# A change to a kernel

A Trainium2 kernel in raw Bass for eight cores. Each change is traced through the code before it is run; then its result is given, and at the end why.

## The inputs

The reference program's inputs, by name, type and shape, before any split over the cores:

~~~text
L0_attn_a_x: float32 [8, 2048, 1024]
L0_attn_a_W_in: float32 [1024, 4096]
L0_attn_a_conv_w: float32 [2048, 1, 4]
L0_attn_a_W_x: float32 [2048, 32]
L0_attn_a_W_dt: float32 [16, 2048]
L0_attn_a_b_dt: float32 [2048]
L0_attn_a_W_Bp: float32 [16, 2048]
L0_attn_a_D_param: float32 [2048]
L0_attn_a_W_out: float32 [2048, 1024]
L0_attn_b_W: float32 [2048, 1024]
L0_ffn_w_gate: int32 [3072, 1024]
L0_ffn_w_up: int32 [3072, 1024]
L0_ffn_w_down: int32 [1024, 3072]
~~~

## The kernel

This version passes the check below. Parts that the changes do not touch are left out, as marked.

~~~python
import math
import numpy as np
import ml_dtypes
import concourse.bass as bass
import concourse.mybir as mybir
from concourse.bass_utils import run_bass_kernel_spmd
F32 = mybir.dt.float32
BF16 = mybir.dt.bfloat16
I32 = mybir.dt.int32
AF = mybir.ActivationFunctionType
ALU = mybir.AluOpType
AX = mybir.AxisListType
P = 128
D = 1024
ND = 8
DI = 2048
NCI = 16
L = 2048
NT = 16
H = 3072
NH = 24
TCM = 512
NKM = L // TCM
NPAIR = NKM * 8
TCF = 512
NKF = L // TCF
EPS = 1e-5
BASE = 16512
TH_MIN = 1.0 - 2.0 * math.exp(-1e-4)
TH_MAX = 1.0 - 2.0 / math.e
def blocks(view, off, step, n, inner):
    return bass.AP(view.tensor, view.offset + off,
                   [list(view.ap[0]), [step, n], [1, inner]])
def build_nc():
    nc = bass.Bass("TRN2", target_bir_lowering=False)
    x_ext = nc.dram_tensor("x", [L, D], F32, kind="ExternalInput")
    w_in = nc.dram_tensor("w_in", [16 * P, 2048], F32, kind="ExternalInput")
    conv_wt = nc.dram_tensor("conv_wt", [P, 64], F32, kind="ExternalInput")
# ... lines 39 to 44 left out
    wgu_i = nc.dram_tensor("wgu_i", [H, 2048], I32, kind="ExternalInput")
    wd_i = nc.dram_tensor("wd_i", [H, D], I32, kind="ExternalInput")
    ident_e = nc.dram_tensor("ident", [P, P], BF16, kind="ExternalInput")
    mask_e = nc.dram_tensor("mask", [P, P], F32, kind="ExternalInput")
    out_ext = nc.dram_tensor("out", [L, D], F32, kind="ExternalOutput")
    xs1 = nc.dram_tensor("xs1", [L, D], F32)
    xs2 = nc.dram_tensor("xs2", [L, D], F32)
    xs3 = nc.dram_tensor("xs3", [L, D], F32)
    wgu_c = nc.dram_tensor("wgu_c", [H, 2048], BF16)
    wd_c = nc.dram_tensor("wd_c", [H, D], BF16)
    def sb(name, off, cols, dt, rows=P):
        return nc.alloc_sbuf_tensor_at(name, [rows, cols], dt, offset=off)
    ident = sb("ident_s", BASE, 128, BF16)
    mask = sb("mask_s", BASE + 256, 128, F32)
    convw = sb("convw", BASE + 768, 64, F32)
    dpar = sb("dpar", BASE + 1024, 16, F32)
    carry = sb("carry", BASE + 1088, 16, F32)
    eps = sb("eps", BASE + 1152, 4, F32)
# ... lines 63 to 65 left out
    bns = sb("bns", BASE + 1632, 24, F32)
    fmv = sb("fmv", BASE + 1728, 8, F32)
    fsd = sb("fsd", BASE + 1760, 8, F32)
    frstd = sb("frstd", BASE + 1792, 8, F32)
    fnmr = sb("fnmr", BASE + 1824, 8, F32)
# ... lines 71 to 79 left out
    F0 = BASE + 2560
    win = sb("win", F0, 32768, BF16)
    wout = sb("wout", F0 + 65536, 16384, BF16)
    xnt = [sb(f"xnt{i}", F0 + 98304 + i * 8192, 4096, BF16) for i in range(2)]
# ... lines 84 to 89 left out
    sz = [sb(f"sz{i}", F0 + 176192 + i * 2048, 1024, BF16) for i in range(2)]
    xnb = [sb(f"xnb{i}", F0 + 180288 + i * 2048, 1024, BF16) for i in range(2)]
    wx = sb("wx", F0 + 184384, NCI * 48, BF16)
    xp = sb("xp", F0 + 185920, 512, BF16, rows=48)
    wdb = sb("wdb", F0 + 186944, 2048, BF16, rows=48)
    xt = [sb(f"xt{i}", F0 + 191040 + i * 4096, 1024, F32) for i in range(4)]
# ... lines 96 to 123 stand in the diff
    d_mst = [S(f"d_mst{i}") for i in range(4)]
    d_wgc, d_wdc = S("d_wgc"), S("d_wdc")
    d_wgu = [S(f"d_wgu{i}") for i in range(8)]
    d_wd = [S(f"d_wd{i}") for i in range(8)]
    d_xr = [S(f"d_xr{i}") for i in range(3)]
    d_fst = [S(f"d_fst{i}") for i in range(3)]
# ... lines 130 to 133 left out
    m_tr, m_xcmm, m_cv, m_zmm = S("m_tr"), S("m_xcmm"), S("m_cv"), S("m_zmm")
    m_xp, m_db, m_wo = S("m_xp"), S("m_db"), S("m_wo")
    m_sd, m_xcev, m_u, m_sz, m_th, m_a = (S("m_sd"), S("m_xcev"), S("m_u"), S("m_sz"),
                                          S("m_th"), S("m_a"))
    m_init, m_wincast, m_mv, m_xn, m_xnt = (S("m_init"), S("m_wincast"), S("m_mv"), S("m_xn"),
                                            S("m_xnt"))
    m_xpe, m_ub, m_clip, m_scan, m_y, m_res = (S("m_xpe"), S("m_ub"), S("m_clip"), S("m_scan"),
                                               S("m_y"), S("m_res"))
    m_diag, m_g = S("m_diag"), S("m_g")
    f_mv, f_sd, f_xn, f_tr, f_xnt = S("f_mv"), S("f_sd"), S("f_xn"), S("f_tr"), S("f_xnt")
    f_umm, f_silu, f_h = S("f_umm"), S("f_silu"), S("f_h")
    f_dn, f_res = S("f_dn"), S("f_res")
    a_mv, a_sd, a_st, a_xn, a_tr, a_xnt = (S("a_mv"), S("a_sd"), S("a_st"), S("a_xn"),
                                           S("a_tr"), S("a_xnt"))
    a_kmm, a_vmm, a_kev, a_vev = S("a_kmm"), S("a_vmm"), S("a_kev"), S("a_vev")
# ... lines 149 to 160 stand in the diff
    stores = {}
    n_st = [0, 0, 0]
    for r, key in enumerate(ring):
# ... lines 164 to 166 left out
    def tile_of(f, c, tt):
        return (f * NKF + c) * 4 + tt
    def stored(f, c):
        out = {}
        for cc in range(c + 1):
            for tt in range(4):
# ... lines 173 to 180 stand in the diff
            if n >= 8:
                e.wait_ge(d_wgu[n % 8], 16 * (n // 8))
            e.dma_start(wgu[hi][:], wgu_c[hi * P:(hi + 1) * P, :]).then_inc(d_wgu[n % 8], 16)
        def load_down(f, hi):
            n = f * NH + hi
            if n >= 8:
                e.wait_ge(d_wd[n % 8], 16 * (n // 8))
            e.dma_start(wd[hi][:], wd_c[hi * P:(hi + 1) * P, :]).then_inc(d_wd[n % 8], 16)
        def load_x(f, kind, c, tt):
            r = ring_at[(f, kind, c, tt)]
# ... lines 191 to 204 stand in the diff
                load_x(f, "res", c, tt)
        def load_a(t):
            if t >= 3:
                e.wait_ge(a_xn, t - 2)
            e.dma_start(ar[t % 3][:], xs2[t * P:(t + 1) * P, :]).then_inc(d_ar[t % 3], 16)
        def load_core(q):
# ... lines 211 to 247 stand in the diff
            for tt in range(4):
                t = 4 * k + tt
                e.wait_ge(m_res, t + 1)
                e.dma_start(xs1[t * P:(t + 1) * P, :], xt[tt][:]).then_inc(d_mst[tt], 16)
# ... lines 252 to 267 stand in the diff
            load_x(0, "res", 3, tt)
        e.wait_ge(f_h, 4 * NH)
# ... lines 270 to 287 left out
        for hi in range(8):
# ... lines 289 to 292 left out
        for hi in range(8, NH):
            load_gate_up(1, hi)
        e.wait_ge(a_av, NT)
        for hi in range(NH):
# ... lines 297 to 303 left out
    def pe_program(e):
        def m_transpose(j, tt):
# ... lines 306 to 312 stand in the diff
                e.wait_ge(m_sz, 8 * (j - 1))
            for dj in range(ND):
                i = e.transpose(tb[4 + tt % 2][:, dj * P:(dj + 1) * P],
                                xnb[tt % 2][:, dj * P:(dj + 1) * P], ident[:])
            i.then_inc(m_tr, 1)
        def in_proj(k, slab, bank):
            for half in range(2):
                for dj in range(ND):
                    col = slab * 2048 + dj * 256 + half * P
# ... lines 322 to 325 left out
        def xc_pair(n):
            k, p = divmod(n, 8)
            if p == 0:
                e.wait_ge(m_xnt, 4 * k + 4)
                if k >= 2:
                    e.wait_ge(m_res, 4 * (k - 2) + 3)
            if k == 0:
                e.wait_ge(m_wincast, p + 1)
            if n >= 1:
                e.wait_ge(m_xcev, n)
            in_proj(k, p, 0).then_inc(m_xcmm, 1)
        def z_pair(n):
            k, p = divmod(n, 8)
            if k == 0:
                e.wait_ge(d_wz[p], 16)
            if n >= 1:
                e.wait_ge(m_sz, n)
            else:
                e.wait_ge(m_xnt, 8)
            in_proj(k, 8 + p, 4).then_inc(m_zmm, 1)
        def conv(n):
            k, p = divmod(n, 8)
            e.wait_ge(m_diag, n + 1)
            e.wait_ge(m_xcev, n + 1)
            if n >= 1:
                e.wait_ge(m_u, n)
            if p == 0 and k >= 2:
                e.wait_ge(m_res, 4 * (k - 2) + 4)
            for half in range(2):
                for hl in range(2):
                    for j in range(4):
                        col = ((half * 2 + hl) * 4 + j) * P
# ... lines 358 to 361 left out
        def x_proj(k):
            e.wait_ge(m_u, 8 * k + 8)
            if k == 0:
                e.wait_ge(d_wx, 16)
            else:
                e.wait_ge(m_th, 16 * k)
# ... lines 368 to 372 left out
        def dt_b(n, half):
            k, p = divmod(n, 8)
            ci = 2 * p + half
            if ci == 0:
                e.wait_ge(m_xpe, k + 1)
                if k == 0:
                    e.wait_ge(d_wdb, 32)
            if 2 * n + half:
                e.wait_ge(m_th, 2 * n + half)
                e.wait_ge(m_ub, 2 * n + half)
            e.matmul(psb[6], wdb[0:17, ci * P:(ci + 1) * P], xp[0:17, :], start=True, stop=True)
            e.matmul(psb[7], wdb[32:48, ci * P:(ci + 1) * P], xp[32:48, :],
                     start=True, stop=True).then_inc(m_db, 1)
        def out_proj(k, tt, c0, c1):
            t = 4 * k + tt
# ... lines 388 to 397 stand in the diff
                    e.wait_ge(m_res, t - 2)
            for ci in range(c0, c1):
                if tt == 0 and ci % 2 == 0:
                    e.wait_ge(m_g, 8 * k + ci // 2 + 1)
                for half in range(2):
                    i = e.matmul(psb[2 * (tt % 2) + half],
                                 yb[:, ci * TCM + tt * P:ci * TCM + (tt + 1) * P],
                                 wout[:, ci * D + half * 512:ci * D + (half + 1) * 512],
# ... lines 406 to 411 stand in the diff
            xc_pair(p)
            if p >= 1:
                conv(p - 1)
            if p == 6:
                m_transpose(1, 0)
                m_transpose(1, 1)
# ... lines 418 to 451 stand in the diff
                                    fxn[tt % 2][:, dj * P:(dj + 1) * P], ident[:])
                i.then_inc(f_tr, 1)
        def a_transpose(g):
            for t in (2 * g, 2 * g + 1):
# ... lines 456 to 458 left out
                else:
                    e.wait_ge(f_h, 4 * NH)
                for dj in range(ND):
                    i = e.transpose(tb[t % 2][:, dj * P:(dj + 1) * P],
                                    axn[t % 2][:, dj * P:(dj + 1) * P], ident[:])
                i.then_inc(a_tr, 1)
# ... lines 465 to 490 stand in the diff
                        e.wait_ge(f_res, t - 1)
                    elif c == NKF - 1:
                        e.wait_ge(f_res, tile_of(f, c, 0))
                    for hi in range(NH):
                        if tt == 0:
                            e.wait_ge(f_h, q0 + hi + 1)
                            if c == 0:
                                n = f * NH + hi
# ... lines 499 to 505 stand in the diff
                    if f == 0 and c == 3 and tt >= 1:
                        a_transpose(tt - 1)
# ... lines 508 to 539 left out
        def attention():
# ... lines 541 to 549 left out
            for it in range(NT + 2):
# ... lines 551 to 568 left out
                if 1 <= it <= NT:
                    q = it - 1
                    e.wait_ge(a_exp, q + 1)
                    for g in range((q + 8) // 8):
                        if q >= 1 and g == 0:
                            e.wait_ge(a_ptev, ptg[q - 1] + 1)
                        if g == 1:
# ... lines 576 to 582 stand in the diff
                                            probs[q % 2][:, ci * P:(ci + 1) * P], ident[:])
# ... lines 584 to 590 stand in the diff
                    if it >= 9:
                        e.wait_ge(a_ptev, ptg[it])
                    for dj in range(ND):
                        i = e.transpose(tb[7][:, dj * P:(dj + 1) * P],
                                        fxn[tt % 2][:, dj * P:(dj + 1) * P], ident[:])
                    i.then_inc(f_tr, 1)
                if it >= 2:
# ... lines 598 to 601 left out
                    for half in range(2):
                        for ci in range(q + 1):
                            i = e.matmul(psb[4 + half], probt[q % 2][:, ci * P:(ci + 1) * P],
# ... lines 605 to 621 stand in the diff
                e.wait_ge(m_cv, n - 1)
                e.wait_ge(m_diag, n)
            e.copy(blocks(xcr[n % 2][:], 4, 520, 2, TCM), ps_s[:, 0:1024]).then_inc(m_xcev, 1)
        def u_out(n):
# ... lines 626 to 631 left out
            e.activation(u[:, 2 * p * TCM:2 * (p + 1) * TCM], ps_s[:, 1024:2048], AF.Silu
                         ).then_inc(m_u, 1)
        def th_out(n, half):
# ... lines 635 to 639 left out
            e.activation(th[n % 2][:, half * TCM:(half + 1) * TCM], psb[6], AF.Tanh, scale=0.5
                         ).then_inc(m_th, 1)
        def z_out(n):
# ... lines 643 to 645 left out
            e.activation(sz[n % 2][:], ps_s[:, 2048:3072], AF.Silu).then_inc(m_sz, 1)
        def decay(n):
# ... lines 648 to 657 stand in the diff
        for p in range(8):
            xc_out(p)
# ... lines 660 to 664 left out
        for n in range(NPAIR):
            k, p = divmod(n, 8)
            if k + 1 < NKM and p >= 2:
                u_out(n + 6)
            th_out(n, 0)
# ... lines 670 to 684 stand in the diff
            e.wait_ge(a_mv, g + 1)
            e.activation(asd[:, 2 * g:2 * g + 2], blocks(amv[:], 4 * g + 1, 2, 2, 1), AF.Sqrt,
                         bias=eps[:, 0:1]).then_inc(a_sd, 1)
        def store(f, c, tt):
            r = ring_at[(f, "res", c, tt)]
            t = c * 4 + tt
            e.wait_ge(f_res, tile_of(f, c, tt) + 1)
            dst = xs2 if f == 0 else out_ext
# ... lines 693 to 708 stand in the diff
                        a_sqrt(tt)
                    store(f, c, tt)
        def attention():
            for c in range(NKF):
                if 1 <= c <= 2:
                    a_sqrt(2 * c + 3)
                for j in range(8):
# ... lines 716 to 718 left out
                    e.copy(vt[:, tt * 1024 + half * 512:tt * 1024 + (half + 1) * 512],
                           psb[2 + b % 6]).then_inc(a_vev, 1)
                    if c <= 1 and j == 1:
                        a_sqrt(2 * c + 4)
            for it in range(NT + 2):
                if it < NT:
# ... lines 725 to 729 left out
                        e.wait_ge(a_ptr, ptg[q - 1])
                    e.activation(probs[q % 2][:, 0:width], ps_s[:, sbase:sbase + width], AF.Exp,
# ... lines 732 to 738 stand in the diff
                    q = it - 1
                    e.wait_ge(d_cr[q % 9], 16 * (q // 9 + 1))
                    e.activation(cr[q % 9][:], cr[q % 9][:], AF.Identity, bias=anmr[:, q:q + 1],
                                 scale=aonepr[:, q:q + 1]).then_inc(a_xpn, 1)
                if it >= 2:
# ... lines 744 to 751 stand in the diff
    def dve_program(e):
        def mean_var(tiles, outs):
            for j in range(2):
                for half in range(2):
                    e.bn_stats(bns[:, j * 12 + half * 6:j * 12 + half * 6 + 6],
                               tiles[j][:, half * 512:(half + 1) * 512])
            e.drain()
# ... lines 759 to 774 stand in the diff
            if n >= 2:
                e.wait_ge(m_tr, n - 1)
            e.tensor_scalar(xnb[tt % 2][:], xt[tt][:], frstd[:, tt:tt + 1], fnmr[:, tt:tt + 1],
                            op0=ALU.mult, op1=ALU.add).then_inc(m_xn, 1)
        def m_evac(j, tt):
            e.wait_ge(m_tr, 4 * j + tt + 1)
            e.tensor_copy(blocks(xnt[j % 2][:], tt * P, TCM, ND, P), tb[4 + tt % 2]
                          ).then_inc(m_xnt, 1)
        def w_cast(g):
            e.wait_ge(d_win[g % 4], 16 * (g // 4 + 1))
            e.tensor_copy(win[:, g * 2048:(g + 1) * 2048], win_stage[g % 4][:]
                          ).then_inc(m_wincast, 1)
        def xp_out(k):
            e.wait_ge(m_xp, k + 1)
            e.tensor_copy(xp[0:16, :], psb[6][0:16, :])
            e.tensor_copy(xp[32:48, :], psb[6][32:48, :]).then_inc(m_xpe, 1)
        def ub_out(n, half):
# ... lines 792 to 794 left out
            if half == 0:
                e.wait_ge(m_u, n + 1)
                if n >= 2:
                    e.wait_ge(m_g, n - 1)
            e.tensor_mul(ub[n % 2][:, half * TCM:(half + 1) * TCM],
                         u[:, ci * TCM:(ci + 1) * TCM], psb[7]).then_inc(m_ub, 1)
        def clip(n):
            e.wait_ge(m_th, 2 * n + 2)
            e.tensor_scalar(th[n % 2][:], th[n % 2][:], TH_MIN, TH_MAX, op0=ALU.max, op1=ALU.min
                            ).then_inc(m_clip, 1)
        def scan(n):
# ... lines 806 to 809 left out
            e.drain()
# ... lines 811 to 816 left out
            e.drain()
# ... lines 818 to 824 left out
        def m_residual(k, tt):
            t = 4 * k + tt
            e.wait_ge(d_x[tt], 16 * X_RES[k])
            e.wait_ge(m_wo, t + 1)
            for half in range(2):
# ... lines 830 to 835 stand in the diff
                e.wait_ge(d_xr[r % 3], 16 * (r // 3 + 1))
            mean_var([xr[r % 3] for r in rs],
                     [fmv[:, 2 * tt:2 * tt + 2] for tt in (2 * gi, 2 * gi + 1)]).then_inc(f_mv, 1)
        def inv_sd(mv, sdt, rs, nm, c0, n):
            e.reciprocal(rs[:, c0:c0 + n], sdt[:, c0:c0 + n])
            e.drain()
# ... lines 842 to 853 stand in the diff
                e.tensor_scalar(fxn[j][:], xr[r % 3][:], frstd[:, tt:tt + 1], fnmr[:, tt:tt + 1],
                                op0=ALU.mult, op1=ALU.add).then_inc(f_xn, 1)
# ... lines 856 to 862 stand in the diff
            ts = (2 * g, 2 * g + 1)
            for t in ts:
                e.wait_ge(d_ar[t % 3], 16 * (t // 3 + 1))
            mean_var([ar[t % 3] for t in ts], [amv[:, 2 * t:2 * t + 2] for t in ts]
                     ).then_inc(a_mv, 1)
        def a_norm(g):
            e.wait_ge(a_sd, g + 1)
            inv_sd(amv, asd, arstd, anmr, 2 * g, 2)
            e.tensor_scalar_add(aonepr[:, 2 * g:2 * g + 2], arstd[:, 2 * g:2 * g + 2], 1.0)
            e.drain()
            for t in (2 * g, 2 * g + 1):
# ... lines 874 to 880 stand in the diff
            for t in (2 * g, 2 * g + 1):
                e.wait_ge(a_tr, t + 1)
                if t == 0:
                    e.wait_ge(f_umm, 4 * NH)
                e.tensor_copy(blocks(axnt[:], t * P, 2048, ND, P), tb[t % 2]).then_inc(a_xnt, 1)
# ... lines 886 to 896 left out
        def ffn(f):
            for c in range(NKF):
                q0 = (f * NKF + c) * NH
# ... lines 900 to 912 stand in the diff
                            f_norm(f, c + 1, hi // 8)
                        if hi in (8, 16):
# ... lines 915 to 937 left out
        def attention():
# ... lines 939 to 956 left out
            for it in range(NT + 2):
                if it < NT:
                    q = it
                    width = (q + 1) * P
# ... lines 961 to 966 stand in the diff
                    e.reduce_max(nmax[:, q:q + 1], ps_s[:, sbase:sbase + width], axis=AX.X,
                                 negate=True).then_inc(a_nmax, 1)
                if 1 <= it <= NT:
                    q = it - 1
                    for g in range((q + 8) // 8):
# ... lines 972 to 975 left out
                        e.tensor_copy(probt[q % 2][:, g * 1024:g * 1024 + cnt * P],
                                      tb[6 + g][:, 0:cnt * P]).then_inc(a_ptev, 1)
                    e.reciprocal(recip[:, q:q + 1], rsum[:, q:q + 1])
                if it >= 2:
# ... lines 980 to 982 left out
                    e.drain()
# ... lines 984 to 988 left out
                if it == 5:
                    for tt in (0, 2):
                        e.drain()
# ... lines 992 to 1018 stand in the diff
                e.tensor_copy(dst, blocks(convw[:], 0, 4, NCI, 4))
                e.drain()
# ... lines 1021 to 1042 stand in the diff
        w_cast(7)
        m_evac(1, 0)
        m_norm(1, 2)
        m_evac(1, 1)
        m_norm(1, 3)
        m_evac(1, 2)
        m_evac(1, 3)
        xp_out(0)
        for k in range(NKM):
            for p in range(8):
                n = 8 * k + p
# ... lines 1054 to 1083 stand in the diff
    def pool_program(e):
        def keep(n):
            p = n % 8
            e.wait_ge(m_xcev, n + 1)
# ... lines 1088 to 1090 left out
        def taps(n):
# ... lines 1092 to 1099 left out
            e.tensor_mul(blocks(diag[n % 2][:], 0, P, 16, P), one, each).then_inc(m_diag, 1)
        def gated(n):
# ... lines 1102 to 1110 left out
            e.tensor_mul(yb[:, 2 * p * TCM:2 * (p + 1) * TCM], th[n % 2][:], sz[n % 2][:]
                         ).then_inc(m_g, 1)
# ... lines 1113 to 1119 stand in the diff
            taps(p)
            if p in (3, 5):
# ... lines 1122 to 1124 left out
        for g in range(4):
            e.dma_start(wout[:, g * 4096:(g + 1) * 4096], w_out[:, g * 4096:(g + 1) * 4096]
                        ).then_inc(d_wout, 16)
        for n in range(NPAIR):
            if n + 7 < NPAIR - 8:
# ... lines 1130 to 1140 stand in the diff
            for dj in range(ND):
                e.dma_start(wt[halfw][:, dj * 1024:(dj + 1) * 1024],
                            wt_at[dj * P:(dj + 1) * P, halfw * 1024:(halfw + 1) * 1024]
# ... lines 1144 to 1153 left out
def kernel(L0_attn_a_x, L0_attn_a_W_in, L0_attn_a_conv_w, L0_attn_a_W_x,
# ... lines 1155 to 1163 left out
    conv_wt = np.ascontiguousarray(
# ... lines 1165 to 1180 left out
    wgu_i = np.ascontiguousarray(np.concatenate(
        [np.asarray(w, np.int32).reshape(NH, P, ND, P).transpose(0, 3, 2, 1).reshape(NH, P, 1024)
         for w in (L0_ffn_w_gate, L0_ffn_w_up)], axis=2).reshape(H, 2048))
    wd_i = np.ascontiguousarray(np.asarray(L0_ffn_w_down, np.int32).T)
    ident = np.eye(P).astype(ml_dtypes.bfloat16)
    mask = np.where(np.tril(np.ones((P, P), bool)), 0.0,
# ... lines 1187 to 1199 left out
~~~

## The check

Each version is built for the chip and then run in the instruction-level simulator with its race detector on. The run must end, and the outputs must be finite and agree with the reference within bounds. A version can fail by a data race, a semaphore race, a deadlock, NaN or inf, wrong values, a read of memory that it has not written, or a refusal by the build. The simulator fills memory that was never written with NaN and refuses most reads of bytes that still belong to an earlier tile. The race detector takes semaphore waits and drains, with what follows from them, as order. Queue order serves between TensorE's matmuls and transposes, except in the row-tile case below; on another engine it does not order a compute instruction's write after an earlier compute instruction's read, whatever the distance. It also counts as data races, when nothing orders them, two engines on one PSUM bank and 32-partition quadrant, reads included; two matmuls from different row tiles of one tiling mode into one bank and quadrant; and two Pool instructions in which different Q7 cores both read or both write the same 16 partitions, the cores being counted from each operand's start partition. A wait on an engine's compute instruction covers its earlier compute instructions. Most reads of SBUF or PSUM bytes last written under another tensor's name are refused, padding included.

## Change 1, to the kernel above

~~~diff
--- before.py
+++ after.py
@@ -96,28 +96,31 @@
     win_stage = [sb(f"win_stage{i}", F0 + o, 2048, F32)
                  for i, o in enumerate((131072, 139264, 147456, 155648))]
     wgu = [sb(f"wgu{i}", F0 + i * 4096, 2048, BF16) for i in range(NH)]
-    wd = [sb(f"wd{i}", F0 + 98304 + i * 2048, 1024, BF16) for i in range(NH)]
-    hsb = sb("hsb", F0 + 147456, 12288, BF16)
-    fxnt = [sb(f"fxnt{i}", F0 + 172032 + i * 8192, 4096, BF16) for i in range(2)]
-    fxn = [sb(f"fxn{i}", F0 + 188416 + i * 2048, 1024, BF16) for i in range(2)]
-    gs = [sb(f"gs{i}", F0 + 192512 + i * 2048, 512, F32) for i in range(2)]
-    xr = [sb(f"xr{i}", F0 + 196608 + i * 4096, 1024, F32) for i in range(3)]
+    fxnt = [sb(f"fxnt{i}", F0 + 98304 + i * 8192, 4096, BF16) for i in range(2)]
+    wd = [sb(f"wd{i}", F0 + 114688 + i * 2048, 1024, BF16) for i in range(NH)]
+    hsb = [sb(f"hsb{i}", F0 + (163840 if i < 8 else 168000) + i * 1024, 512, BF16)
+           for i in range(NH)]
+    gs = [sb(f"gs{i}", F0 + 172032 + i * 2048, 512, F32) for i in range(2)]
+    fxn = [sb(f"fxn{i}", F0 + 192576 + i * 2048, 1024, BF16) for i in range(2)]
+    xr = [sb(f"xr{i}", F0 + 196672 + i * 4096, 1024, F32) for i in range(3)]
     wt = [sb(f"wt{i}", F0 + i * 16384, 8192, BF16) for i in range(2)]
     axnt = sb("axnt", F0 + 32768, 16384, BF16)
     kt = sb("kt", F0 + 65536, 16384, BF16)
-    vt = sb("vt", F0 + 98304, 16384, BF16)
-    probs = [sb(f"probs{i}", F0 + 131072 + i * 4096, 2048, BF16) for i in range(2)]
-    probt = [sb(f"probt{i}", F0 + 139264 + i * 4096, 2048, BF16) for i in range(2)]
-    ar = [sb("ar0", F0 + 180224, 1024, F32), sb("ar1", F0 + 184320, 1024, F32),
-          sb("ar2", F0 + 192512, 1024, F32)]
-    axn = [sb(f"axn{i}", F0 + 188416 + i * 2048, 1024, BF16) for i in range(2)]
-    cr = [sb(f"cr{i}", F0 + 147456 + i * 4096, 1024, F32) for i in range(6)] + ar
+    vt = sb("vt", F0 + 114688, 16384, BF16)
+    probs = [sb(f"probs{i}", F0 + 147456 + i * 4096, 2048, BF16) for i in range(2)]
+    probt = [sb(f"probt{i}", F0 + 155648 + i * 4096, 2048, BF16) for i in range(2)]
+    ar = [sb("ar0", F0 + 106496, 1024, F32), sb("ar1", F0 + 110592, 1024, F32),
+          sb("ar2", F0 + 172032, 1024, F32)]
+    axn = [sb(f"axn{i}", F0 + 192576 + i * 2048, 1024, BF16) for i in range(2)]
+    cr = [sb(f"cr{i}", F0 + o, 1024, F32)
+          for i, o in enumerate((163840, 167936, 176192, 180288, 184384, 188480))] + ar
     ps_s = nc.alloc_psum_tensor("ps_s", [P, 4096], F32)
     psb = [ps_s[:, i * 512:(i + 1) * 512] for i in range(8)]
     tb = [psb[i].bitcast(BF16) for i in range(8)]
     def S(name):
         return nc.alloc_semaphore(name)
-    d_const, d_wx, d_wdb, d_wout = S("d_const"), S("d_wx"), S("d_wdb"), S("d_wout")
+    d_const, d_mask, d_wx, d_wdb, d_wout = (S("d_const"), S("d_mask"), S("d_wx"), S("d_wdb"),
+                                           S("d_wout"))
     d_win = [S(f"d_win{i}") for i in range(4)]
     d_wz = [S(f"d_wz{i}") for i in range(8)]
     d_x = [S(f"d_x{i}") for i in range(4)]
@@ -149,12 +152,15 @@
     a_sc, a_nmax, a_exp, a_xpn = S("a_sc"), S("a_nmax"), S("a_exp"), S("a_xpn")
     a_ptr, a_ptev, a_av, a_x3 = S("a_ptr"), S("a_ptev"), S("a_av"), S("a_x3")
     ptg = [sum((q + 8) // 8 for q in range(qi)) for qi in range(NT + 1)]
+    def normed_in(f, c):
+        return c in ((2, 3), (1, 2, 3))[f]
+    LN2 = 8
+    def ln_of(f, c, tt):
+        return (LN2 + c * 4 if f else (c - 2) * 4) + tt
     ring = []
     for f in range(2):
-        if f == 0:
-            ring += [(f, "ln", 0, tt) for tt in range(4)]
         for c in range(NKF):
-            if c + 1 < NKF:
+            if normed_in(f, c + 1):
                 ring += [(f, "ln", c + 1, tt) for tt in range(4)]
             ring += [(f, "res", c, tt) for tt in range(4)]
     ring_at = {key: r for r, key in enumerate(ring)}
@@ -173,8 +179,8 @@
                 r = ring_at[(f, "res", cc, tt)]
                 out[r % 3] = stores[(f, "res", cc, tt)]
         return sorted(out.items())
-    X_LN = (1, 2, 3, 5)
-    X_RES = (4, 6, 7, 8)
+    X_LN = (1, 2, 3, 5, 7, 9)
+    X_RES = (4, 6, 8, 10)
     def sp_program(e):
         def load_gate_up(f, hi):
             n = f * NH + hi
@@ -191,14 +197,14 @@
             if r >= 3:
                 pf, pkind, pc, ptt = ring[r - 3]
                 if pkind == "ln":
-                    e.wait_ge(f_xn, tile_of(pf, pc, ptt) + 1)
+                    e.wait_ge(f_xn, ln_of(pf, pc, ptt) + 1)
                 else:
                     e.wait_ge(d_fst[r % 3], 16 * stores[ring[r - 3]])
             t = c * 4 + tt
             src = xs1 if f == 0 else xs3
             e.dma_start(xr[r % 3][:], src[t * P:(t + 1) * P, :]).then_inc(d_xr[r % 3], 16)
         def load_chunk(f, c):
-            if c + 1 < NKF:
+            if normed_in(f, c + 1):
                 for tt in range(4):
                     load_x(f, "ln", c + 1, tt)
             for tt in range(4):
@@ -211,37 +217,35 @@
             if q >= 9:
                 e.wait_ge(d_ast[q % 9], 16 * (q // 9))
             if q in (9, 10, 11, 12):
-                e.wait_ge(f_xn, 16 + q - 9 + 1)
+                e.wait_ge(f_xn, LN2 + q - 9 + 1)
             e.dma_start(cr[q % 9][:], xs2[q * P:(q + 1) * P, :]).then_inc(d_cr[q % 9], 16)
-        e.dma_start(ident[:], ident_e[:]).then_inc(d_const, 16)
-        e.dma_start(convw[:], conv_wt[:]).then_inc(d_const, 16)
+        for tt in range(2, 4):
+            e.dma_start(xt[tt][:], x_ext[tt * P:(tt + 1) * P, :]).then_inc(d_x[tt], 16)
         e.dma_start(dpar[:], d_par[:]).then_inc(d_const, 16)
-        e.dma_start(mask[:], mask_e[:]).then_inc(d_const, 16)
         for g in range(8):
             if g >= 4:
                 e.wait_ge(m_wincast, g - 3)
             e.dma_start(win_stage[g % 4][:], w_in[g * P:(g + 1) * P, :]).then_inc(d_win[g % 4], 16)
+        e.dma_start(mask[:], mask_e[:]).then_inc(d_mask, 16)
         for k in range(NKM):
-            if k + 2 < NKM:
-                for tt in range(4):
-                    if k == 0:
-                        e.wait_ge(m_xn, 4 + tt + 1)
-                    else:
-                        e.wait_ge(d_mst[tt], 16 * k)
-                    t = 4 * (k + 2) + tt
-                    e.dma_start(xt[tt][:], x_ext[t * P:(t + 1) * P, :]).then_inc(d_x[tt], 16)
             for tt in range(4):
-                if k + 2 < NKM:
-                    e.wait_ge(m_xn, 4 * (k + 2) + tt + 1)
+                if k == 0:
+                    e.wait_ge(m_xn, 4 + tt + 1)
                 else:
                     e.wait_ge(d_mst[tt], 16 * k)
+                t = 4 * ((k + 2) % 4) + tt
+                src = x_ext if k < 2 else xs1
+                e.dma_start(xt[tt][:], src[t * P:(t + 1) * P, :]).then_inc(d_x[tt], 16)
+            for tt in range(4):
+                e.wait_ge(m_xn, 4 * (k + 2) + tt + 1)
                 t = 4 * k + tt
                 e.dma_start(xt[tt][:], x_ext[t * P:(t + 1) * P, :]).then_inc(d_x[tt], 16)
-            if k == NKM - 1:
+            if k == 2:
                 e.wait_ge(m_xcmm, NPAIR)
                 e.wait_ge(d_wgc, 16 * NH)
                 for hi in range(8):
                     load_gate_up(0, hi)
+            elif k == 3:
                 e.wait_ge(m_zmm, NPAIR)
                 for hi in range(8, 16):
                     load_gate_up(0, hi)
@@ -252,16 +256,13 @@
         e.wait_ge(m_wo, NT)
         e.wait_ge(m_res, NT)
         e.wait_ge(m_g, NPAIR)
-        for tt in range(4):
-            e.wait_ge(d_mst[tt], 16 * NKM)
-        for tt in range(3):
-            load_x(0, "ln", 0, tt)
         for hi in range(16, NH):
             load_gate_up(0, hi)
-        load_x(0, "ln", 0, 3)
         e.wait_ge(d_wdc, 16 * NH)
         for hi in range(NH):
             load_down(0, hi)
+        for tt in range(4):
+            e.wait_ge(d_mst[tt], 16 * NKM)
         for c in range(NKF - 1):
             load_chunk(0, c)
         for tt in range(3):
@@ -306,7 +307,7 @@
             n = 4 * j + tt
             e.wait_ge(m_xn, n + 1)
             if n == 0:
-                e.wait_ge(d_const, 16 * 4)
+                e.wait_ge(d_const, 16 * 3)
             if n >= 2:
                 e.wait_ge(m_xnt, n - 1)
             if j >= 2:
@@ -388,10 +389,12 @@
             if c0 == 0:
                 if t == 0:
                     e.wait_ge(d_wout, 16 * 4)
-                if tt == 0:
-                    e.wait_ge(m_xcev, min(8 * k + 16, NPAIR))
+                if tt < 2 and k == NKM - 1:
+                    e.wait_ge(f_h, 7 + tt)
+                elif tt == 0:
+                    e.wait_ge(m_xcev, 8 * k + 16)
                 elif tt == 1:
-                    e.wait_ge(m_u, min(8 * k + 16, NPAIR))
+                    e.wait_ge(m_u, 8 * k + 16)
                 if tt >= 2:
                     e.wait_ge(m_res, t - 1)
                 elif t >= 4:
@@ -406,6 +409,27 @@
                                  start=(ci == 0), stop=(ci == NCI - 1))
             if c1 == NCI:
                 i.then_inc(m_wo, 1)
+        def gate_up(f, c, hi):
+            q = (f * NKF + c) * NH + hi
+            if c == 0:
+                n = f * NH + hi
+                e.wait_ge(d_wgu[n % 8], 16 * (n // 8 + 1))
+            if f == 0 and c == 0:
+                if hi == 0:
+                    e.wait_ge(m_xnt, 20)
+                if hi in (0, 1):
+                    e.wait_ge(m_res, 11 + hi)
+                elif hi in (8, 9):
+                    e.wait_ge(m_res, 15 + hi - 8)
+            if q >= 2:
+                e.wait_ge(f_h, q - 1)
+            for gu in range(2):
+                for dj in range(ND):
+                    col = gu * 1024 + dj * P
+                    i = e.matmul(psb[2 * (hi % 2) + gu], wgu[hi][:, col:col + P],
+                                 fxnt[c % 2][:, dj * 512:(dj + 1) * 512],
+                                 start=(dj == 0), stop=(dj == ND - 1))
+            i.then_inc(f_umm, 1)
         for tt in range(4):
             m_transpose(0, tt)
         for p in range(8):
@@ -418,34 +442,39 @@
         m_transpose(1, 2)
         m_transpose(1, 3)
         conv(7)
+        z_pair(0)
         x_proj(0)
         for k in range(NKM):
             for p in range(8):
                 n = 8 * k + p
                 dt_b(n, 0)
-                z_pair(n)
+                if n == 0:
+                    xc_pair(8)
+                else:
+                    z_pair(n)
                 dt_b(n, 1)
                 if k + 1 < NKM:
-                    xc_pair(n + 8)
+                    if n:
+                        xc_pair(n + 8)
                     if p >= 1:
                         conv(n + 7)
+                else:
+                    gate_up(0, 0, p)
             if k + 1 < NKM:
                 conv(8 * k + 15)
-            if k + 2 < NKM:
-                m_transpose(k + 2, 0)
-                m_transpose(k + 2, 1)
+            m_transpose(k + 2, 0)
+            m_transpose(k + 2, 1)
             out_proj(k, 0, 0, 14)
             if k + 1 < NKM:
                 x_proj(k + 1)
-            if k + 2 < NKM:
-                m_transpose(k + 2, 2)
-                m_transpose(k + 2, 3)
+            m_transpose(k + 2, 2)
+            m_transpose(k + 2, 3)
             out_proj(k, 0, 14, NCI)
             for tt in range(1, 4):
                 out_proj(k, tt, 0, NCI)
         def f_transpose(f, c, gi):
             for tt in (2 * gi, 2 * gi + 1):
-                n = tile_of(f, c, tt)
+                n = ln_of(f, c, tt)
                 e.wait_ge(f_xn, n + 1)
                 for dj in range(ND):
                     i = e.transpose(tb[4 + tt][:, dj * P:(dj + 1) * P],
@@ -465,26 +494,22 @@
         def ffn(f):
             for c in range(NKF):
                 q0 = (f * NKF + c) * NH
-                e.wait_ge(f_xnt, tile_of(f, c, 3) + 1)
-                for hi in range(NH):
-                    if c == 0:
-                        n = f * NH + hi
-                        e.wait_ge(d_wgu[n % 8], 16 * (n // 8 + 1))
-                    if q0 + hi >= 2:
-                        e.wait_ge(f_h, q0 + hi - 1)
-                    for gu in range(2):
-                        for dj in range(ND):
-                            col = gu * 1024 + dj * P
-                            i = e.matmul(psb[2 * (hi % 2) + gu], wgu[hi][:, col:col + P],
-                                         fxnt[c % 2][:, dj * 512:(dj + 1) * 512],
-                                         start=(dj == 0), stop=(dj == ND - 1))
-                    i.then_inc(f_umm, 1)
-                    if c + 1 < NKF and hi in (7, 15):
+                if normed_in(f, c) or f == 1:
+                    e.wait_ge(f_xnt, ln_of(f, c, 3) + 1)
+                else:
+                    e.wait_ge(m_xnt, 20 + 4 * c)
+                for hi in range(8 if f == 0 and c == 0 else 0, NH):
+                    gate_up(f, c, hi)
+                    if normed_in(f, c + 1) and hi in (7, 15):
                         if hi == 7 and tile_of(f, c, 0):
                             e.wait_ge(f_res, tile_of(f, c, 0))
                         f_transpose(f, c + 1, hi // 8)
-                if c + 1 < NKF:
-                    e.wait_ge(f_xnt, tile_of(f, c + 1, 3) + 1)
+                if normed_in(f, c + 1):
+                    e.wait_ge(f_xnt, ln_of(f, c + 1, 3) + 1)
+                elif f == 0 and c == 0:
+                    e.wait_ge(m_xnt, 24)
+                    e.wait_ge(m_th, 2 * NPAIR)
+                    e.wait_ge(m_ub, 2 * NPAIR)
                 for tt in range(4):
                     t = tile_of(f, c, tt)
                     if tt >= 2:
@@ -499,7 +524,7 @@
                                 e.wait_ge(d_wd[n % 8], 16 * (n // 8 + 1))
                         for half in range(2):
                             i = e.matmul(psb[4 + 2 * (tt % 2) + half],
-                                         hsb[:, hi * 512 + tt * P:hi * 512 + (tt + 1) * P],
+                                         hsb[hi][:, tt * P:(tt + 1) * P],
                                          wd[hi][:, half * 512:(half + 1) * 512],
                                          start=(hi == 0), stop=(hi == NH - 1))
                     i.then_inc(f_dn, 1)
@@ -576,7 +601,7 @@
                             if q >= 9:
                                 e.wait_ge(a_ptev, ptg[q])
                             if q <= 10:
-                                e.wait_ge(f_xnt, 16 + min(q - 6, 4) if q < 10 else 20)
+                                e.wait_ge(f_xnt, LN2 + min(q - 6, 4))
                         last = min(q + 1, g * 8 + 8)
                         for ci in range(g * 8, last):
                             i = e.transpose(tb[6 + g][:, (ci - g * 8) * P:(ci - g * 8 + 1) * P],
@@ -584,7 +609,7 @@
                         i.then_inc(a_ptr, 1)
                 if 7 <= it <= 10:
                     tt = it - 7
-                    n = 16 + tt
+                    n = LN2 + tt
                     e.wait_ge(f_xn, n + 1)
                     if tt >= 1:
                         e.wait_ge(f_xnt, n)
@@ -605,17 +630,15 @@
                                          vt[:, ci * 1024 + half * 512:ci * 1024 + (half + 1) * 512],
                                          start=(ci == 0), stop=(ci == q))
                     i.then_inc(a_av, 1)
-        f_transpose(0, 0, 0)
-        f_transpose(0, 0, 1)
         ffn(0)
         attention()
         e.wait_ge(a_x3, NT)
         ffn(1)
     def act_program(e):
         def m_sqrt(j):
-            e.wait_ge(m_mv, j + 1)
+            e.wait_ge(m_mv, 2 * j + 2)
             e.activation(fsd[:, 0:4], blocks(fmv[:], 1, 2, 4, 1), AF.Sqrt, bias=eps[:, 0:1]
-                         ).then_inc(m_sd, 1)
+                         ).then_inc(m_sd, 2)
         def xc_out(n):
             e.wait_ge(m_xcmm, n + 1)
             if n >= 2:
@@ -648,10 +671,25 @@
             e.wait_ge(m_clip, n + 1)
             e.activation(th[n % 2][:], th[n % 2][:], AF.Ln, scale=-math.e / 2, bias=ehalf[:, 0:1]
                          ).then_inc(m_a, 1)
+        def gate_out(f, c, hi):
+            q = (f * NKF + c) * NH + hi
+            e.wait_ge(f_umm, q + 1)
+            if q >= 2:
+                e.wait_ge(f_h, q - 1)
+            e.activation(gs[hi % 2][:], psb[2 * (hi % 2)], AF.Silu, scale=1.0 / 127.0
+                         ).then_inc(f_silu, 1)
+        for tt in range(2):
+            e.dma_start(xt[tt][:], x_ext[tt * P:(tt + 1) * P, :]).then_inc(d_x[tt], 16)
+        e.dma_start(ident[:], ident_e[:]).then_inc(d_const, 16)
+        e.dma_start(convw[:], conv_wt[:]).then_inc(d_const, 16)
+        e.wait_ge(m_init, 1)
+        for g in range(2):
+            e.wait_ge(m_mv, g + 1)
+            e.activation(fsd[:, 2 * g:2 * g + 2], blocks(fmv[:], 4 * g + 1, 2, 2, 1), AF.Sqrt,
+                         bias=eps[:, 0:1]).then_inc(m_sd, 1)
         for tt in range(4):
-            e.dma_start(xt[tt][:], x_ext[tt * P:(tt + 1) * P, :]).then_inc(d_x[tt], 16)
-        e.wait_ge(m_init, 1)
-        m_sqrt(0)
+            e.wait_ge(m_tr, tt + 1)
+            e.copy(blocks(xnt[0][:], tt * P, TCM, ND, P), tb[4 + tt % 2]).then_inc(m_xnt, 1)
         for tt in range(4):
             e.wait_ge(m_xn, tt + 1)
             e.dma_start(xt[tt][:], x_ext[(4 + tt) * P:(5 + tt) * P, :]).then_inc(d_x[tt], 16)
@@ -670,15 +708,17 @@
             z_out(n)
             th_out(n, 1)
             decay(n)
-            if k + 2 < NKM and p == 3:
+            if p == 3:
                 m_sqrt(k + 2)
-            if k + 1 < NKM:
+            if k + 1 == NKM:
+                gate_out(0, 0, p)
+            else:
                 xc_out(n + 8)
                 if p == 7:
                     u_out(n + 7)
                     u_out(n + 8)
         def f_sqrt(f, c, gi):
-            e.wait_ge(f_mv, (f * NKF + c) * 2 + gi + 1)
+            e.wait_ge(f_mv, ln_of(f, c, 0) // 2 + gi + 1)
             e.activation(fsd[:, 2 * gi:2 * gi + 2], blocks(fmv[:], 4 * gi + 1, 2, 2, 1), AF.Sqrt,
                          bias=eps[:, 0:1]).then_inc(f_sd, 1)
         def a_sqrt(g):
@@ -693,16 +733,11 @@
             e.dma_start(dst[t * P:(t + 1) * P, :], xr[r % 3][:]).then_inc(d_fst[r % 3], 16)
         def ffn(f):
             for c in range(NKF):
-                q0 = (f * NKF + c) * NH
-                for hi in range(NH):
-                    e.wait_ge(f_umm, q0 + hi + 1)
-                    if hi >= 2:
-                        e.wait_ge(f_h, q0 + hi - 1)
-                    elif f == 1 and c == 0 and hi == 0:
+                for hi in range(8 if f == 0 and c == 0 else 0, NH):
+                    if f == 1 and c == 0 and hi == 0:
                         e.wait_ge(d_ast[8], 16)
-                    e.activation(gs[hi % 2][:], psb[2 * (hi % 2)], AF.Silu, scale=1.0 / 127.0
-                                 ).then_inc(f_silu, 1)
-                    if c + 1 < NKF and hi in (3, 11):
+                    gate_out(f, c, hi)
+                    if normed_in(f, c + 1) and hi in (3, 11):
                         f_sqrt(f, c + 1, hi // 8)
                 for tt in range(4):
                     if f == 0 and c == 3:
@@ -732,7 +767,7 @@
                                  bias=nmax[:, q:q + 1], accum_out=rsum[:, q:q + 1]
                                  ).then_inc(a_exp, 1)
                 if it == 6:
-                    e.wait_ge(f_mv, 10)
+                    e.wait_ge(f_mv, LN2 // 2 + 2)
                     e.activation(fsd[:, 0:4], blocks(fmv[:], 1, 2, 4, 1), AF.Sqrt, bias=eps[:, 0:1]
                                  ).then_inc(f_sd, 2)
                 if 1 <= it <= NT:
@@ -744,8 +779,6 @@
                     q = it - 2
                     e.wait_ge(a_x3, q + 1)
                     e.dma_start(xs3[q * P:(q + 1) * P, :], cr[q % 9][:]).then_inc(d_ast[q % 9], 16)
-        f_sqrt(0, 0, 0)
-        f_sqrt(0, 0, 1)
         ffn(0)
         attention()
         ffn(1)
@@ -759,16 +792,14 @@
             for j in range(2):
                 i = e.bn_aggr(outs[j], bns[:, j * 12:j * 12 + 12])
             return i
-        def m_stats(j):
-            for tt in range(4):
+        def m_stats(j, g):
+            for tt in (2 * g, 2 * g + 1):
                 e.wait_ge(d_x[tt], 16 * X_LN[j])
-            for g in (0, 2):
-                i = mean_var(xt[g:g + 2], [fmv[:, 2 * tt:2 * tt + 2] for tt in (g, g + 1)])
-                e.drain()
-            e.memset(bns[:, 0:1], 0.0).then_inc(m_mv, 1)
-        def m_rstd(j):
-            e.wait_ge(m_sd, j + 1)
-            inv_sd(fmv, fsd, frstd, fnmr, 0, 4)
+            mean_var(xt[2 * g:2 * g + 2], [fmv[:, 2 * tt:2 * tt + 2] for tt in (2 * g, 2 * g + 1)]
+                     ).then_inc(m_mv, 1)
+        def m_rstd(j, g, n):
+            e.wait_ge(m_sd, 2 * j + g + n // 2)
+            inv_sd(fmv, fsd, frstd, fnmr, 2 * g, n)
             e.drain()
         def m_norm(j, tt):
             n = 4 * j + tt
@@ -830,6 +861,9 @@
                 part = xt[tt][:, half * 512:(half + 1) * 512]
                 i = e.tensor_add(part, part, psb[2 * (tt % 2) + half])
             i.then_inc(m_res, 1)
+        def hidden(f, c, hi):
+            e.wait_ge(f_silu, (f * NKF + c) * NH + hi + 1)
+            e.tensor_mul(hsb[hi][:], gs[hi % 2][:], psb[2 * (hi % 2) + 1]).then_inc(f_h, 1)
         def f_stats(f, c, gi):
             rs = [ring_at[(f, "ln", c, 2 * gi + j)] for j in range(2)]
             for r in rs:
@@ -842,12 +876,12 @@
             return e.scalar_tensor_tensor(nm[:, c0:c0 + n], blocks(mv[:], 2 * c0, 2, n, 1), -1.0,
                                           rs[:, c0:c0 + n], op0=ALU.mult, op1=ALU.mult)
         def f_norm(f, c, gi):
-            e.wait_ge(f_sd, (f * NKF + c) * 2 + gi + 1)
+            e.wait_ge(f_sd, ln_of(f, c, 0) // 2 + gi + 1)
             inv_sd(fmv, fsd, frstd, fnmr, 2 * gi, 2)
             e.drain()
             for j in range(2):
                 tt = 2 * gi + j
-                t = tile_of(f, c, tt)
+                t = ln_of(f, c, tt)
                 r = ring_at[(f, "ln", c, tt)]
                 if t >= 2:
                     e.wait_ge(f_tr, t - 1)
@@ -856,7 +890,7 @@
         def f_evac(f, c, gi):
             for j in range(2):
                 tt = 2 * gi + j
-                e.wait_ge(f_tr, tile_of(f, c, tt) + 1)
+                e.wait_ge(f_tr, ln_of(f, c, tt) + 1)
                 e.tensor_copy(blocks(fxnt[c % 2][:], tt * P, 512, ND, P), tb[4 + tt]
                               ).then_inc(f_xnt, 1)
         def a_stats(g):
@@ -874,7 +908,7 @@
                 if t >= 2:
                     e.wait_ge(a_tr, t - 1)
                 else:
-                    e.wait_ge(f_tr, 16)
+                    e.wait_ge(f_tr, LN2)
                 e.tensor_scalar(axn[t % 2][:], ar[t % 3][:], arstd[:, t:t + 1], anmr[:, t:t + 1],
                                 op0=ALU.mult, op1=ALU.add).then_inc(a_xn, 1)
         def a_evac(g):
@@ -900,13 +934,11 @@
                 if f == 1 and c == 0:
                     for s in range(6):
                         e.wait_ge(d_ast[s], 16 * 2)
-                for hi in range(NH):
-                    e.wait_ge(f_silu, q0 + hi + 1)
+                for hi in range(8 if f == 0 and c == 0 else 0, NH):
                     if hi == 0 and q0:
                         e.wait_ge(f_dn, tile_of(f, c, 0))
-                    e.tensor_mul(hsb[:, hi * 512:(hi + 1) * 512], gs[hi % 2][:],
-                                 psb[2 * (hi % 2) + 1]).then_inc(f_h, 1)
-                    if c + 1 < NKF:
+                    hidden(f, c, hi)
+                    if normed_in(f, c + 1):
                         if hi in (2, 10):
                             f_stats(f, c + 1, hi // 8)
                         if hi in (5, 13):
@@ -961,6 +993,8 @@
                     sbase = (q % 2) * 1024 if q <= 7 else 0
                     nsl = (width + 511) // 512
                     e.wait_ge(a_sc, q + 1)
+                    if q == 0:
+                        e.wait_ge(d_mask, 16)
                     diag = ps_s[:, sbase + q * P:sbase + (q + 1) * P]
                     e.tensor_add(diag, diag, mask[:])
                     e.drain()
@@ -992,27 +1026,36 @@
                         mean_var(cr[tt:tt + 2], [fmv[:, 2 * j:2 * j + 2] for j in (tt, tt + 1)]
                                  ).then_inc(f_mv, 1)
                 if it == 6:
-                    e.wait_ge(f_sd, 10)
+                    e.wait_ge(f_sd, LN2 // 2 + 2)
                     inv_sd(fmv, fsd, frstd, fnmr, 0, 4)
                     e.drain()
                 if 6 <= it <= 9:
                     tt = it - 6
                     if tt >= 2:
-                        e.wait_ge(f_tr, 16 + tt - 1)
+                        e.wait_ge(f_tr, LN2 + tt - 1)
                     else:
                         e.wait_ge(a_tr, 16)
                     e.tensor_scalar(fxn[tt % 2][:], cr[tt][:], frstd[:, tt:tt + 1],
                                     fnmr[:, tt:tt + 1], op0=ALU.mult, op1=ALU.add).then_inc(f_xn, 1)
                 if 7 <= it <= 10:
                     tt = it - 7
-                    e.wait_ge(f_tr, 16 + tt + 1)
+                    e.wait_ge(f_tr, LN2 + tt + 1)
                     e.tensor_copy(blocks(fxnt[0][:], tt * P, 512, ND, P), tb[7]).then_inc(f_xnt, 1)
         e.memset(eps[:], EPS)
         e.memset(ehalf[:], math.e / 2)
         e.memset(carry[:], 0.0)
         e.memset(halo[:], 0.0)
-        e.memset(xp[0:32, :], 1.0)
-        e.wait_ge(d_const, 16 * 4)
+        e.memset(xp[0:32, :], 1.0).then_inc(m_init, 1)
+        m_stats(0, 0)
+        e.drain()
+        m_stats(0, 1)
+        m_rstd(0, 0, 2)
+        m_norm(0, 0)
+        m_norm(0, 1)
+        m_rstd(0, 1, 2)
+        m_norm(0, 2)
+        m_norm(0, 3)
+        e.wait_ge(d_const, 16 * 3)
         for hl in range(2):
             dst = blocks(whl[:], 4 * hl, 8, NCI, 4)
             if hl == 0:
@@ -1021,22 +1064,13 @@
             else:
                 e.tensor_sub(dst, blocks(convw[:], 0, 4, NCI, 4), blocks(whl[:], 0, 8, NCI, 4)
                              ).then_inc(m_init, 1)
-        m_stats(0)
-        w_cast(0)
-        m_rstd(0)
-        m_norm(0, 0)
-        m_norm(0, 1)
-        m_evac(0, 0)
-        m_norm(0, 2)
-        m_evac(0, 1)
-        m_norm(0, 3)
-        m_evac(0, 2)
-        m_evac(0, 3)
-        for g in range(1, 5):
+        for g in range(5):
             w_cast(g)
-        m_stats(1)
+        m_stats(1, 0)
+        e.drain()
+        m_stats(1, 1)
         w_cast(5)
-        m_rstd(1)
+        m_rstd(1, 0, 4)
         m_norm(1, 0)
         m_norm(1, 1)
         w_cast(6)
@@ -1054,30 +1088,27 @@
                 ub_out(n, 0)
                 ub_out(n, 1)
                 clip(n)
-                if k + 2 < NKM:
-                    if p == 2:
-                        m_stats(k + 2)
-                    elif p == 4:
-                        m_rstd(k + 2)
-                        m_norm(k + 2, 0)
-                        m_norm(k + 2, 1)
+                if p == 2:
+                    m_stats(k + 2, 0)
+                    e.drain()
+                    m_stats(k + 2, 1)
+                elif p == 4:
+                    m_rstd(k + 2, 0, 4)
+                    m_norm(k + 2, 0)
+                    m_norm(k + 2, 1)
                 scan(n)
-            if k + 2 < NKM:
-                m_evac(k + 2, 0)
-                m_norm(k + 2, 2)
-                m_evac(k + 2, 1)
-                m_norm(k + 2, 3)
+                if k + 1 == NKM:
+                    hidden(0, 0, p)
+            m_evac(k + 2, 0)
+            m_norm(k + 2, 2)
+            m_evac(k + 2, 1)
+            m_norm(k + 2, 3)
             if k + 1 < NKM:
                 xp_out(k + 1)
-            if k + 2 < NKM:
-                m_evac(k + 2, 2)
-                m_evac(k + 2, 3)
+            m_evac(k + 2, 2)
+            m_evac(k + 2, 3)
             for tt in range(4):
                 m_residual(k, tt)
-        for gi in range(2):
-            f_stats(0, 0, gi)
-            f_norm(0, 0, gi)
-            f_evac(0, 0, gi)
         ffn(0)
         attention()
         ffn(1)
@@ -1113,7 +1144,7 @@
         e.dma_start(wx[:], w_x[:]).then_inc(d_wx, 16)
         e.dma_start(wdb[0:17, :], w_dt[:]).then_inc(d_wdb, 16)
         e.dma_start(wdb[32:48, :], w_bp[:]).then_inc(d_wdb, 16)
-        e.wait_ge(m_init, 1)
+        e.wait_ge(m_init, 2)
         for p in range(8):
             if p >= 1:
                 keep(p - 1)
@@ -1130,11 +1161,13 @@
                 keep(n + 7)
             if n + 8 < NPAIR:
                 taps(n + 8)
-            if n < NH:
-                e.dma_start(wgu_c[n * P:(n + 1) * P, :], wgu_i[n * P:(n + 1) * P, :]
-                            ).then_inc(d_wgc, 16)
-                e.dma_start(wd_c[n * P:(n + 1) * P, :], wd_i[n * P:(n + 1) * P, :]
-                            ).then_inc(d_wdc, 16)
+            for hi in range(2 * n, min(2 * n + 2, 2 * NH)):
+                if hi < NH:
+                    e.dma_start(wgu_c[hi * P:(hi + 1) * P, :], wgu_i[hi * P:(hi + 1) * P, :]
+                                ).then_inc(d_wgc, 16)
+                else:
+                    lo = (hi - NH) * P
+                    e.dma_start(wd_c[lo:lo + P, :], wd_i[lo:lo + P, :]).then_inc(d_wdc, 16)
             gated(n)
         e.wait_ge(f_umm, 4 * NH)
         for halfw in range(2):
~~~

### Trace

1. The hunks, in order.
   - SBUF map: `fxnt` moves to F0+98304, and `wd`, `hsb` (now 24 tensors), `gs`, `fxn`, `xr`, `vt`, `probs`, `probt`, `ar`, `axn` and `cr` move. `d_mask` is new.
   - `normed_in`, `ln_of` and the ring drop the "ln" loads for f=0 chunks 0 and 1. `X_LN` and `X_RES` become longer.
   - SP: the startup loads are split with ACT, and the k loop loads xs1 rows for k=2,3. The weight loads move earlier, and the `d_mst` wait moves after `load_down`.
   - PE: `d_const` 48, new bank waits in `out_proj`, `gate_up` split out and run in k=3, and the order of `z_pair(0)`/`xc_pair(8)`.
   - ACT: `m_sd` in steps of 2, the startup copies into `xnt[0]`, `gate_out` in k=3.
   - DVE: `m_stats`/`m_rstd` by halves, `hidden` in k=3, m stages for j=4,5, `d_mask`.
   - Pool: `m_init` 2, and the cast loop does two per trip.

2. Startup semaphores. `d_const` gets dpar from SP, and ident and convw from ACT: 48, as waited. mask has `d_mask`, waited at q=0. `m_init` is 1 after the memsets and 2 after `tensor_sub`; ACT waits 1 and Pool waits 2. `m_sd`: ACT's two halves give 1 and 2, while `m_rstd(0,0,2)` waits 1 and `m_rstd(0,1,2)` waits 2. `m_sqrt(1)` adds 2, giving 4, and `m_rstd(1,0,4)` waits 2+0+2=4. These agree. The `bns` reuse between halves has `e.drain()`.

3. `m_xnt` has two incrementing engines: ACT does 1..4, DVE does 5 on. Could they mix? `m_evac(1,0)` waits `m_tr` 5. `m_transpose(1,0)` stands behind `xc_pair(0)`, which waits `m_xnt` 4. Order holds.

4. Loads of `xt[tt]`, counted by `d_x`: chunk 0 (1), chunk 1 (2), chunk 2 (3), res 0 (4), chunk 3 (5), res 1 (6), ln of xs1 chunk 0 (7), res 2 (8), ln of xs1 chunk 1 (9), res 3 (10). `X_LN=(1,2,3,5,7,9)` and `X_RES=(4,6,8,10)` match. The xs1 read at k=2 stands after `d_mst[tt]` 32, so the stores of rows t (k=0) have landed; at k=3 the wait is 48. This read after a store is ordered by the full count, as the Trainium skill's DMA page asks.

5. Weights. At k=2, `load_gate_up(0, 0..7)` covers F0 to F0+32768, which are slabs 0..7 of `win`. SP has waited `m_xcmm` 32, so the `xc_pair` reads of those slabs are over. At k=3, slabs 8..15 wait `m_zmm` 32. That wait cannot hang through `gate_up(0,0,p)`, because p=0..7 needs only the first eight loads.

6. PSUM banks in k=3. `gate_up` for hi=0 uses banks 0,1 and waits `m_res` 11 (out_proj(2,2), banks 0,1). hi=1 uses banks 2,3 and waits 12. `out_proj(3,0)` waits `f_h` 7 (hi=6, banks 0,1), and tt=1 waits 8. hi=8 waits `m_res` 15 and hi=9 waits 16. No xc or conv uses banks 0..3 in k=3. Closed.

7. Who writes the bytes that `gate_up(0,0,0)` streams? It reads `fxnt[c % 2][:, dj * 512:(dj + 1) * 512]` with c=0, thus tensor `fxnt0` at F0+98304, 8192 bytes. Its wait is `e.wait_ge(m_xnt, 20)`, which is 16 for j=0..3 plus four from `m_evac(4, tt)`. That function writes `blocks(xnt[j % 2][:], tt * P, TCM, ND, P)` with j=4, thus `xnt0`, declared `sb(f"xnt{i}", F0 + 98304 + i * 8192, 4096, BF16)`. Address, size and layout coincide (TCM = 512), so the numbers would be those wanted.

8. Does any instruction write under the name `fxnt0` before this read? The only writers of `fxnt` are `f_evac` and the attention stage's copy at `7 <= it <= 10`. `f_evac(0, c, ...)` now runs only where `normed_in(0, c)` holds, so first for c=2, during chunk 1. The old lines `f_stats(0, 0, gi)`, `f_norm` and `f_evac(0, 0, gi)` are removed. So at the first `gate_up`, every byte of `fxnt0` was last written as `xnt0`. Two calls to `alloc_sbuf_tensor_at` make two tensors with different names. The check refuses most reads of bytes last written under another tensor's name. The same holds for chunk 1: `fxnt1` is read after `m_xnt` 24, with its bytes written as `xnt1` by `m_evac(5, tt)`. This is met on every schedule, in k=3 at p=0.

9. Do other new aliases have the same trait? `hsb[hi]` is written by `hidden` under its own name before the down matmuls. `wgu` and `wd` are written by their loads. `fxn[j]` in `f_norm` is written before its transposes. `cr` shares the `ar` objects, so names agree there. Only `fxnt` leans on another name.

10. One more place: `hsb[22]` starts at F0+168000+22528 = F0+190528 and ends at F0+191552, while `xt[0]` starts at F0+191040. `hsb[23]` reaches F0+192576, also in `xt[0]`. `hidden(0,0,22)` waits `f_silu`, which goes back through `gate_up` to `d_wgu`. The SP load behind that is issued after `m_res` 16, but now before the moved `d_mst[tt]` 16*NKM waits. The last store reads `xt[0]` into xs1, and issue order on SP is not completion order. In the printed lines nothing orders that DMA read before DVE's write of `hsb[22]`. This is a possible data race, but it comes at hi=22, well after hi=0 of the same chunk.

11. `hsb[0..7]` lie at F0+163840 to F0+172032, inside the left-out tensors of lines 84 to 89. Whether those are idle in k=3 cannot be told from the printed lines.

12. Weighing. The startup counts, the `xt` loads, the weight loads and the PSUM banks close. The first `gate_up` should be refused, since it reads `fxnt0` where the bytes still belong to `xnt0`; this needs no timing. The race between the `xt[0]` store and `hsb[22]` lies later in the run. The forecast is a refused read.

Verdict before the run: it reads memory that it has not written, or goes out of bounds (chance of passing: 6 in 100).

### Result

The version read memory that it had not written, or went out of bounds.

~~~text
RuntimeError: Attempt to read data for sbuf tensor fxnt0_119 (id: 82) accessed memory that's potentially conflicting with
  - xnt0_68 (line 56, 
~~~

## Trying a fix

Step 8 found it: the message's `fxnt0_119` is the tensor `gate_up` reads for f=0, c=0, and `xnt0_68` is the one `m_evac(4, tt)` wrote; the message is cut after "line 56". Chunk 1 repeats it. Step 10's missing order before `hsb[22]` is also closed.

~~~diff
--- before.py
+++ after.py
@@ -424,9 +424,10 @@
             if q >= 2:
                 e.wait_ge(f_h, q - 1)
+            moving = xnt[c % 2] if f == 0 and c < 2 else fxnt[c % 2]
             for gu in range(2):
                 for dj in range(ND):
                     col = gu * 1024 + dj * P
                     i = e.matmul(psb[2 * (hi % 2) + gu], wgu[hi][:, col:col + P],
-                                 fxnt[c % 2][:, dj * 512:(dj + 1) * 512],
+                                 moving[:, dj * 512:(dj + 1) * 512],
                                  start=(dj == 0), stop=(dj == ND - 1))
             i.then_inc(f_umm, 1)
@@ -864,4 +865,6 @@
         def hidden(f, c, hi):
             e.wait_ge(f_silu, (f * NKF + c) * NH + hi + 1)
+            if f == 0 and c == 0 and hi == 22:
+                e.wait_ge(d_mst[0], 16 * NKM)
             e.tensor_mul(hsb[hi][:], gs[hi % 2][:], psb[2 * (hi % 2) + 1]).then_inc(f_h, 1)
         def f_stats(f, c, gi):
~~~

Chunks 0 and 1 of f=0 now read `xnt` under the name that wrote it; later chunks keep `fxnt`, filled by `f_evac` or the attention copy. Addresses and counts stay. The new DVE wait for 64 on `d_mst[0]` covers the last store from `xt[0]`, which needs only `m_res` 13, so it cannot deadlock. Aliases in left-out lines, first reached now, are the main risk. Chance of passing: 80 in 100.

The patched version passed the check.

The run confirms the name repair in chunks 0 and 1; a chip run was not made. That part only quiets the check: the matmuls stream the same bytes after the same waits. "Step 10's missing order" is false: the `d_wgu[6]` wait already gives it. The added `d_mst[0]` wait is more order than needed and can go. "needs only `m_res` 13" is false: SP first passes `e.wait_ge(m_zmm, NPAIR)` and `m_xn` 24 before that store.

## Why change 1 failed

The rule comes from the check's statement: most reads of bytes last written under another tensor's name are refused, even where address, layout and wait are right. Before the change, `f_evac(0, 0, gi)` wrote the first chunk under the reader's own name. By the code a chip would read the same bytes after the same wait, so only the checker objects here; a chip run was not made.

The trace in hindsight. Steps 7 and 8 decided it.

Step 10 is false in "nothing orders that DMA read before DVE's write of `hsb[22]`". That write follows `gate_up` 22, which waits `d_wgu[6]` at 48. That load is issued on SP after the store, and both span 128 partitions, hence 16 engines each. Within one queue of one engine, a later packet's write comes after an earlier packet's read, so the full count covers the store's read of `xt[0]`. The patched version adds a wait there, so its pass does not test this point; the order follows from the code. Step 12 is false in the same way where it counts a race between the `xt[0]` store and `hsb[22]` later in the run.

Step 11 rested on left-out lines; the patched version keeps that layout and passed.

Step 1 is false in that `X_RES` becomes longer: only `X_LN` grows, from four entries to six, while `X_RES` keeps four entries with new values, as step 4 uses them.

To carry over. When a change lets one phase hand data to the next through a second tensor allocated at the same offset, check that the reader uses the writer's tensor name; equal bytes and a correct wait do not satisfy this checker.
